# A change to a kernel

A Trainium2 kernel in Tile for eight cores. Each change is traced through the code before it is run; then its result is given, and at the end why.

## The inputs

From the reference program:

~~~python
kernel_name = 'mk_adj_ffn_d1_adj_256_03cdb2'
~~~

The reference program's inputs, by name, type and shape, before any split over the cores:

~~~text
x: bfloat16 [4096, 256]
adj: bfloat16 [4096, 4096]
L0_gnn_W: bfloat16 [256, 256]
L0_gnn_a: bfloat16 [512, 1]
L0_gnn_w_ih: bfloat16 [768, 256]
L0_gnn_w_hh: bfloat16 [768, 256]
L0_gnn_b_ih: bfloat16 [768]
L0_gnn_b_hh: bfloat16 [768]
L0_ffn_gate_w: bfloat16 [256, 16]
L0_ffn_gate_b: bfloat16 [16]
L0_ffn_w1: bfloat16 [16, 256, 512]
L0_ffn_w2: bfloat16 [16, 256, 512]
L0_ffn_w3: bfloat16 [16, 512, 256]
~~~

## The kernel

This version passes the check below. Parts that the changes do not touch are left out, as marked.

~~~python
from contextlib import ExitStack
import concourse.tile as tile
import concourse.bass as bass
from concourse import mybir
from concourse import dve_ops
from concourse.masks import make_identity
BF = mybir.dt.bfloat16
F16 = mybir.dt.float16
F32 = mybir.dt.float32
I32 = mybir.dt.int32
U32 = mybir.dt.uint32
ALU = mybir.AluOpType
AF = mybir.ActivationFunctionType
ET = mybir.EngineType
AX = mybir.AxisListType
SH = ("core_a", "core_b", "hbm")
GROUPS = [list(range(8))]
SYNC = mybir.DependencyInfo(mybir.DependencyClass.Sync, mybir.DependencyReason.DATA)
def input_shard_spec():
    return {"x": (SH, None), "adj": (SH, None)}
def kernel(tc, ins, outs):
    nc = tc.nc
    V, A, PE, GP, SP = nc.vector, nc.scalar, nc.tensor, nc.gpsimd, nc.sync
    T4 = range(4)
    def spool(name):
        return tc.sbuf_pool(name=name, bufs=1, reuse_waits="tile")
    chain = []
    def big_dma(out, in_, depth, after=None):
        i = SP.dma_start(out=out, in_=in_)
        if after is not None:
            tc.add_manual_dep(i.ins, after.ins.name, SYNC, reason="behind the exchange")
        if len(chain) >= depth:
            tc.add_manual_dep(i.ins, chain[-depth].ins.name, SYNC, reason="bounded queue")
        chain.append(i)
        return i
    with ExitStack() as top:
        P = top.enter_context(spool("P"))
        psum = top.enter_context(tc.psum_pool(name="ps", bufs=1))
# ... lines 39 to 46 stand in the diff
        SP.dma_start(out=ar[:], in_=ins["L0_gnn_a"].rearrange("(c p) o -> c (p o)", p=128))
        zc = P.tile([128, 1], F32, name="zc")
        V.memset(zc[:], 0.0)
        wrm = P.tile([128, 1], F32, name="wrm")
        A.activation(out=wrm[:], in_=zc[:], func=AF.Exp)
        idb = P.tile([128, 128], BF, name="idb")
        make_identity(nc, idb[:])
        onesb = P.tile([128, 128], BF, name="onesb")
        V.memset(onesb[:], 1.0)
        onesf = P.tile([128, 128], F32, name="onesf")
        V.memset(onesf[:], 1.0)
        mhalf = P.tile([128, 4], F32, name="mhalf")
        V.memset(mhalf[:], -0.5)
        idf = P.tile([128, 128], F32, name="idf")
        V.tensor_copy(idf[:], idb[:])
        tri = P.tile([128, 128], BF, name="tri")
        u16 = P.tile([16, 4, 16], F32, name="u16")
        iota = P.tile([128, 1024], F16, name="iota")
# ... lines 65 to 71 stand in the diff
        GP.iota(iota[:], pattern=[[1, 1024]], base=0, channel_multiplier=0, allow_small_or_imprecise_dtypes=True)
        GP.iota(iot4[:], pattern=[[0, 4], [1, 16]], base=0, channel_multiplier=0, allow_small_or_imprecise_dtypes=True)
        e7 = P.tile([128, 7], BF, name="e7")
        V.memset(e7[:], 0.0)
        V.memset(e7[:, 2:5], 1.0)
        selA = P.tile([1, 7], BF, name="selA")
        selB = P.tile([1, 7], BF, name="selB")
        V.memset(selA[:], 0.0)
        V.memset(selA[:, 0:2], 1.0)
        V.memset(selB[:], 0.0)
        V.memset(selB[:, 5:7], 1.0)
        bih = P.tile([1, 768], BF, name="bih")
        bhh = P.tile([1, 768], BF, name="bhh")
        beta = P.tile([7, 1], F32, name="beta")
        V.tensor_scalar(out=beta[:], in0=idf[0:7, 3:4], scalar1=-2.0, scalar2=1.0, op0=ALU.mult, op1=ALU.add)
        xTb = P.tile([128, 2, 512], BF, name="xTb")
        r7 = P.tile([7, 512], BF, name="r7")
        mv = P.tile([128, 4, 2], F32, name="mv")
        std = P.tile([128, 4], F32, name="std")
# ... lines 91 to 97 stand in the diff
        hp = P.tile([128, 4, 256], BF, name="hp")
        gwf = P.tile([128, 2, 16], F32, name="gwf")
        gbf = P.tile([128, 16], F32, name="gbf")
        cgf = P.tile([128, 16], F32, name="cgf")
        gb = P.tile([128, 16], BF, name="gb")
        gw = P.tile([128, 2, 16], BF, name="gw")
# ... lines 104 to 110 stand in the diff
            a2 = pool.tile([128, 2, 512], BF, name="w2_%d" % e)
            a3 = pool.tile([128, 4, 256], BF, name="w3_%d" % e)
            big_dma(a1[:], ins["L0_ffn_w1"][e].rearrange("(k p) h -> p k h", p=128), 4)
            big_dma(a2[:], ins["L0_ffn_w2"][e].rearrange("(k p) h -> p k h", p=128), 4)
            big_dma(a3[:], ins["L0_ffn_w3"][e].rearrange("(k p) o -> p k o", p=128), 4)
# ... lines 116 to 142 stand in the diff
            for kf in range(2):
# ... lines 144 to 167 stand in the diff
                for kf in range(2):
                    PE.matmul(psm[:, kd * 2:kd * 2 + 2], lhsT=WT[:, kf, kd, :], rhs=acol[:, kf:4:2], start=(kf == 0), stop=(kf == 1))
            M7 = S.tile([128, 4, 7], BF, name="M7")
# ... lines 171 to 186 stand in the diff
                PE.matmul(psm[:, 16:18], lhsT=onesb[:], rhs=wax[:, kd, 2 * h:2 * h + 2], start=(kd + h == 0), stop=(kd + h == 2))
            for t in T4:
                for (kd, h) in q4:
                    PE.matmul(psm[:, 32 + t * 2:34 + t * 2], lhsT=xTb[:, kd, t * 128:(t + 1) * 128], rhs=wax[:, kd, 2 * h:2 * h + 2], start=(kd + h == 0), stop=(kd + h == 2))
            mc = S.tile([128, 4, 2], F32, name="mc")
            V.tensor_tensor(out=mc[:], in0=mv[:, :, 0:1].broadcast_to([128, 4, 2]), in1=psm[:, 16:18].rearrange("p (t o) -> p t o", t=1).broadcast_to([128, 4, 2]), op=ALU.mult)
            sd = S.tile([128, 4, 2], F32, name="sd")
            V.tensor_tensor(out=mc[:], in0=psm[:, 32:40].rearrange("p (t o) -> p t o", t=4), in1=mc[:], op=ALU.subtract)
            rstv = rstd[:].rearrange("p (t o) -> p t o", o=1)
            V.tensor_tensor(out=sd[:], in0=mc[:], in1=rstv.broadcast_to([128, 4, 2]), op=ALU.mult)
            def corr_rows(ps_ap, n, dst):
# ... lines 198 to 220 stand in the diff
                return bb(4 + turn2[0] % 2)
            def mask_group(g):
                c = g // 2
                pt = tbank()
                for jj in range(2):
# ... lines 226 to 274 stand in the diff
            Tt = {}
            def ts(g):
                Tt[g] = S.tile([128, 1024], BF, name="T", tag="T", bufs=5)
                for jj in range(2):
# ... lines 279 to 299 stand in the diff
                    PE.matmul(prz[t][:], lhsT=xTb[:, k, tok], rhs=whhT[:, k, 0:512], start=(k == 0), stop=False)
                PE.matmul(prz[t][:], lhsT=r7[:, tok], rhs=Crz[:], start=False, stop=False)
            def hidden_n(t):
                tok = slice(t * 128, (t + 1) * 128)
                pg = bk[2 + t // 2][:, (t % 2) * 256:(t % 2) * 256 + 256]
                for k in range(2):
# ... lines 306 to 395 stand in the diff
            nm2 = S.tile([128, 4], F32, name="nm2")
            ve2 = S.tile([128, 4], F32, name="ve2")
            rs2 = S.tile([128, 4], F32, name="rs2")
            x1T = [th[t][:, 0:256].rearrange("p (k i) -> p k i", k=2) for t in T4]
            def gate_scores(t):
                for k in range(2):
                    PE.transpose(prz[t][:, k * 128:(k + 1) * 128], x1[:, t, k * 128:(k + 1) * 128], idf[:])
                A.activation(out=th[t][:, 0:256], in_=prz[t][:, 0:256], func=AF.Copy)
                V.bn_stats(out=st2[:, t, :], in_=x1[:, t, :])
                V.bn_aggr(out=mv2[:, t, :], in_=st2[:, t, :])
                V.tensor_scalar(out=ve2[:, t:t + 1], in0=mv2[:, t, 1:2], scalar1=1e-5, scalar2=None, op0=ALU.add)
                GP.tensor_tensor(out=rs2[:, t:t + 1], in0=ve2[:, t:t + 1], in1=mhalf[:, 0:1], op=ALU.pow)
                V.tensor_scalar(out=nm2[:, t:t + 1], in0=mv2[:, t, 0:1], scalar1=-1.0, scalar2=None, op0=ALU.mult)
            def gate_pick(t):
                for k in range(2):
                    PE.matmul(prz[t][:, 256:272], lhsT=x1T[t][:, k, :], rhs=gwf[:, k, :], start=(k == 0), stop=(k == 1))
                V.scalar_tensor_tensor(out=lg[:, t, :], in0=cgf[:], scalar=nm2[:, t:t + 1], in1=prz[t][:, 256:272], op0=ALU.mult, op1=ALU.add)
                V.scalar_tensor_tensor(out=lg[:, t, :], in0=lg[:, t, :], scalar=rs2[:, t:t + 1], in1=gbf[:], op0=ALU.mult, op1=ALU.add)
                V.max(t8[:, t, :], lg[:, t, :])
# ... lines 415 to 460 stand in the diff
            load_expert(S2, e)
        ss_pool = tc.sbuf_pool(name="B1", bufs=1, reuse_waits="tile")
        with ss_pool as S3, tc.manual_schedule(engines={ET.PE}):
            e12 = S2.tile([128, 4, 2], F32, name="e12")
            V.tensor_copy(e12[:], i8[:, :, 0:2])
            oh1 = S2.tile([128, 4, 16], BF, name="oh1")
            oh2 = S2.tile([128, 4, 16], BF, name="oh2")
            oh = S2.tile([128, 4, 16], BF, name="oh")
            V.tensor_tensor(out=oh1[:], in0=iot4[:], in1=e12[:, :, 0:1].broadcast_to([128, 4, 16]), op=ALU.is_equal)
            V.tensor_tensor(out=oh2[:], in0=iot4[:], in1=e12[:, :, 1:2].broadcast_to([128, 4, 16]), op=ALU.is_equal)
            V.tensor_tensor(out=oh[:], in0=oh1[:], in1=oh2[:], op=ALU.add)
            pr, pc, po = bk[0], bk[1], bk[6]
            for t in T4:
                PE.matmul(pc[0:16, 0:128], lhsT=oh[:, t, :], rhs=onesb[:], start=(t == 0), stop=(t == 3))
            cT = S2.tile([16, 128], F32, name="cT")
            V.tensor_copy(cT[:], pc[0:16, 0:128])
            PE.matmul(pr[:, 0:64], lhsT=tri[:], rhs=oh[:].rearrange("p t e -> p (t e)"), start=True, stop=False)
            for t in range(1, 4):
                for t2 in range(t):
                    PE.matmul(pr[:, t * 16:(t + 1) * 16], lhsT=onesb[:], rhs=oh[:, t2, :], start=False, stop=False)
            PE.matmul(pr[:, 0:64], lhsT=cT[:], rhs=u16[:].rearrange("p t e -> p (t e)"), start=False, stop=True)
            pm = S2.tile([128, 2, 4, 16], F32, name="pm")
            prv = pr[:, 0:64].rearrange("p (t e) -> p t e", t=4)
            V.tensor_tensor(out=pm[:, 0], in0=prv, in1=oh1[:], op=ALU.mult)
            V.tensor_tensor(out=pm[:, 1], in0=prv, in1=oh2[:], op=ALU.mult)
            pos = S2.tile([128, 2, 4], F32, name="pos")
            V.reduce_sum(out=pos[:], in_=pm[:], axis=AX.X)
            PE.matmul(po[0:1, 0:16], lhsT=cT[:, 0:1], rhs=idf[0:16, 0:16], start=True, stop=True)
            PE.matmul(po[0:1, 16:32], lhsT=cT[:, 0:1], rhs=u16[:, 0, :], start=True, stop=True)
            ci = P.tile([1, 32], I32, name="ci")
            V.tensor_scalar(out=ci[:, 0:16], in0=po[0:1, 0:16], scalar1=1.0, scalar2=None, op0=ALU.max)
            V.tensor_copy(ci[:, 16:32], po[0:1, 16:32])
            xg = S2.tile([128, 2, 1280], BF, name="xg")
            GP.memset(xg[:, :, 1024:1280], 0.0)
            yT = S2.tile([128, 2, 1280], BF, name="yT")
            Gs = S2.tile([128, 8, 512], BF, name="Gs")
            Sd = S2.tile([128, 4, 2, 1024], BF, name="Sd")
            Ss = S3.tile([128, 4, 1024], BF, name="Ss")
            dgg = S2.tile([128, 4, 2, 128], BF, name="dgg")
            pxg = [bk[2], bk[3], bk[4], bk[5]]
            gd = S2.tile([128, 4], F32, name="gd")
            V.tensor_tensor(out=gd[:], in0=t8[:, :, 0], in1=t8[:, :, 1], op=ALU.subtract)
            gt = S2.tile([128, 4], F32, name="gt")
            A.activation(out=gt[:], in_=gd[:], func=AF.Tanh, scale=0.5)
            g12 = S2.tile([128, 2, 4], F32, name="g12")
            for t in T4:
                for o in range(2):
                    V.tensor_scalar(out=Sd[:, t, o, :], in0=iota[:], scalar1=pos[:, o, t:t + 1], scalar2=None, op0=ALU.is_equal)
                if t > 0:
                    V.tensor_tensor(out=Ss[:, t, :], in0=Sd[:, t, 0, :], in1=Sd[:, t, 1, :], op=ALU.add)
                srcs = [Sd[:, t, 0, :], Sd[:, t, 1, :]] if t == 0 else [Ss[:, t, :]]
                for i, src in enumerate(srcs):
                    for c in range(2):
                        for d in range(2):
                            PE.matmul(pxg[c * 2 + d][:], lhsT=xnb[:, t, d * 128:(d + 1) * 128], rhs=src[:, c * 512:(c + 1) * 512], start=(t == 0 and i == 0), stop=(t == 3))
            for c in range(2):
                for d in range(2):
                    if d == 0:
                        A.activation(out=xg[:, d, c * 512:(c + 1) * 512], in_=pxg[c * 2 + d][:], func=AF.Copy)
                    else:
                        V.tensor_copy(xg[:, d, c * 512:(c + 1) * 512], pxg[c * 2 + d][:])
            V.tensor_scalar(out=g12[:, 0, :], in0=gt[:], scalar1=0.5, scalar2=0.5, op0=ALU.mult, op1=ALU.add)
            V.tensor_scalar(out=g12[:, 1, :], in0=gt[:], scalar1=-0.5, scalar2=0.5, op0=ALU.mult, op1=ALU.add)
            for t in T4:
                for o in range(2):
                    GP.tensor_scalar(out=dgg[:, t, o, :], in0=idb[:], scalar1=g12[:, o, t:t + 1], scalar2=None, op0=ALU.mult)
        S = top.enter_context(spool("B2"))
        cn, of = [], []
        def load_sizes(q):
            cn.extend(nc.values_load_multi_w_load_instructions(ci[0:1, 4 * q:4 * q + 4], engines=[ET.PE, ET.Activation, ET.DVE], min_val=1, max_val=256, skip_runtime_bounds_check_because="bounded by construction")[1])
            of.extend(nc.values_load_multi_w_load_instructions(ci[0:1, 16 + 4 * q:20 + 4 * q], engines=[ET.Activation, ET.DVE], min_val=0, max_val=1024, skip_runtime_bounds_check_because="bounded by construction")[1])
            for e in range(4 * q, 4 * q + 4):
                PE.move_shape([PE.shape_register(e), PE.shape_register(16 + e)], [[(1, cn[e]), (1, 1), (1, 1), (1, 1)], [(2, cn[e]), (1, 1), (1, 1), (1, 1)]])
                A.move_shape([A.shape_register(e)], [[(1, cn[e] * 2), (1, 1), (1, 1), (1, 1)]])
                V.move_shape([V.shape_register(e)], [[(1, cn[e] * 2), (1, 1), (1, 1), (1, 1)]])
        units = [(e, hf) for e in range(16) for hf in range(2)]
        xes, hids, ytile = {}, {}, {}
        turn = [0]
        def yg_bank():
            turn[0] += 1
            return bk[6 + turn[0] % 2]
        def front(u):
# ... lines 543 to 546 left out
            sp, sa_, sv = PE.shape_register(e), A.shape_register(e), V.shape_register(e)
            if hf == 0:
                xes[e] = S.tile([128, 2, 256], BF, name="xe", tag="xe", bufs=3)
                V.tensor_copy(xes[e][:], xg[:, :, bass.ds(of[e], 256)])
            xe = xes[e]
            hs = [bk[u % 3], bk[3 + u % 3]]
# ... lines 553 to 557 left out
            s1 = S.tile([128, 512], BF, name="s1", tag="s1", bufs=3)
            hid = S.tile([128, 512], BF, name="hid", tag="hid", bufs=4)
            A.activation(out=s1[:].shape_from_register(sa_), in_=hs[0][:].shape_from_register(sa_), func=AF.Silu)
            V.custom_op(dve_ops.TENSOR_MUL_SAT, out=hid[:].shape_from_register(sv), in0=s1[:].shape_from_register(sv), in1=hs[1][:].shape_from_register(sv), s0=3.3e38, s1=-3.3e38)
            hids[u] = hid
        def back(u):
# ... lines 564 to 573 left out
            if hf == 1:
                if e % 3 == 2:
                    V.tensor_copy(yT[:, :, bass.ds(of[e], 256)], y)
                else:
                    A.activation(out=yT[:, :, bass.ds(of[e], 256)], in_=y, func=AF.Copy)
        def return_map(m):
            pg = yg_bank()
            for t in T4:
                for o in range(2):
                    PE.matmul(pg[:, t * 128:(t + 1) * 128], lhsT=Sd[:, t, o, m * 128:(m + 1) * 128], rhs=dgg[:, t, o, :], start=(o == 0), stop=(o == 1))
            if m % 2 == 0:
                A.activation(out=Gs[:, m, :], in_=pg[:], func=AF.Copy)
# ... lines 586 to 596 left out
        for m4 in range(2):
            for mm in range(4):
                m = m4 * 4 + mm
                for db in range(2):
                    PE.transpose(bb(m4)[:, mm * 256 + db * 128: mm * 256 + (db + 1) * 128], yT[:, db, m * 128:(m + 1) * 128], idb[:])
            if m4 == 0:
                A.activation(out=ys[:, 0:4, :].rearrange("p m d -> p (m d)"), in_=bb(0), func=AF.Copy)
            else:
                V.tensor_copy(ys[:, 4:8, :].rearrange("p m d -> p (m d)"), bb(1))
        oall = S.tile([128, 4, 8, 256], BF, name="oall")
        with tc.collective(replica_groups=GROUPS, shared_outs=[oall[:]], sems=4) as cc:
            for t in T4:
                pot = bk[2 + t]
# ... lines 610 to 612 left out
                V.tensor_tensor(out=outl[:], in0=pot[:, 0:256], in1=x1[:, t, :], op=ALU.add)
                inc = cc.remote_dma_broadcast_einops(oall[:, t], outl[:], remote_sem=cc.sems[t], repeat="R p d -> S p R d")
                cc.wait_inc(cc.sems[t], inc, acquire=[oall[:, t]])
        for t in T4:
            SP.dma_start(out=outs[0].rearrange("(r t p) d -> t p r d", p=128, t=4)[t], in_=oall[:, t])
~~~

## The check

Each version is built for the chip and then run in the instruction-level simulator with its race detector on. The run must end, and the outputs must be finite and agree with the reference within bounds. A version can fail by a data race, a semaphore race, a deadlock, NaN or inf, wrong values, a read of memory that it has not written, or a refusal by the build. The simulator fills memory that was never written with NaN and refuses most reads of bytes that still belong to an earlier tile. Tile gives a tile its slot at its first write; tiles of one tag take their slots in the order in which the code first writes them, while other ready work may be reordered; a deadlock over slots is found when the kernel is built. The race detector takes semaphore waits and drains, with what follows from them, as order. Queue order serves between TensorE's matmuls and transposes, except in the row-tile case below; on another engine it does not order a compute instruction's write after an earlier compute instruction's read, whatever the distance. It also counts as data races, when nothing orders them, two engines on one PSUM bank and 32-partition quadrant, reads included; two matmuls from different row tiles of one tiling mode into one bank and quadrant; and two Pool instructions in which different Q7 cores both read or both write the same 16 partitions, the cores being counted from each operand's start partition. A wait on an engine's compute instruction covers its earlier compute instructions. Most reads of SBUF or PSUM bytes last written under another tensor's name are refused, padding included.

## Change 1, to the kernel above

~~~diff
--- before.py
+++ after.py
@@ -39,8 +39,8 @@
         bk = [psum.tile([128, 512], F32, name="bk%d" % i) for i in range(8)]
         def bb(i):
             return bk[i][:].bitcast(BF)
-        xt = P.tile([128, 4, 256], BF, name="xt")
-        SP.dma_start(out=xt[:], in_=ins["x"].rearrange("(t p) d -> p t d", p=128))
+        xt = P.tile([128, 4, 260], BF, name="xt")
+        SP.dma_start(out=xt[:, :, 0:256], in_=ins["x"].rearrange("(t p) d -> p t d", p=128))
         Wt = P.tile([128, 2, 256], BF, name="Wt")
         A.dma_start(out=Wt[:], in_=ins["L0_gnn_W"].rearrange("(k p) f -> p k f", p=128))
         ar = P.tile([4, 128], BF, name="ar")
@@ -65,7 +65,6 @@
         iot4 = P.tile([128, 4, 16], F32, name="iot4")
         Crz = P.tile([7, 512], BF, name="Crz")
         Cn = P.tile([7, 256], BF, name="Cn")
-        Cw = P.tile([7, 256], BF, name="Cw")
         Bn = P.tile([2, 256], BF, name="Bn")
         GP.affine_select(out=tri[:], in_=onesb[:], pattern=[[1, 128]], compare_op=ALU.is_gt, fill=0.0, base=0, channel_multiplier=-1)
         GP.affine_select(out=u16[:], in_=onesf[0:16, 0:64].rearrange("p (t e) -> p t e", t=4), pattern=[[0, 4], [1, 16]], compare_op=ALU.is_gt, fill=0.0, base=0, channel_multiplier=-1)
@@ -91,7 +90,7 @@
         rstd = P.tile([128, 4], F32, name="rstd")
         hrs = P.tile([128, 4], F32, name="hrs")
         h32 = P.tile([128, 4, 256], F32, name="h32")
-        wihT = P.tile([128, 2, 768], BF, name="wihT")
+        wcT = P.tile([128, 2, 768], BF, name="wcT")
         whhT = P.tile([128, 2, 768], BF, name="whhT")
         ghn = P.tile([128, 4, 256], F32, name="ghn")
         x1 = P.tile([128, 4, 256], F32, name="x1")
@@ -104,7 +103,7 @@
         t8 = P.tile([128, 4, 8], F32, name="t8")
         i8 = P.tile([128, 4, 8], U32, name="i8")
         xnb = P.tile([128, 4, 256], BF, name="xnb")
-        NE1 = 8
+        NE1 = 11
         wts = {}
         def load_expert(pool, e):
             a1 = pool.tile([128, 2, 512], BF, name="w1_%d" % e)
@@ -116,27 +115,27 @@
             wts[e] = (a1, a2, a3)
         ALLM = {ET.PE, ET.Activation, ET.DVE, ET.Pool, ET.SP}
         with spool("Aa") as S, tc.manual_schedule(engines=ALLM):
-            dall = S.tile([32, 128], F32, name="dall")
-            wha = S.tile([128, 8, 4 * 257], BF, name="wha")
-            dl = S.tile([4, 128], F32, name="dl")
-            whl = S.tile([128, 4, 257], BF, name="whl")
+            dall = S.tile([32, 256], F32, name="dall")
+            xall = S.tile([128, 8, 4 * 260], BF, name="xall")
+            dl = S.tile([4, 256], F32, name="dl")
             wih = S.tile([128, 6, 256], BF, name="wih")
             whh = S.tile([128, 6, 256], BF, name="whh")
+            wihT = S.tile([128, 2, 768], BF, name="wihT")
             adjp = {}
             def load_adj(c, after=None):
-                adjp[c] = S.tile([128, 4, 512], BF, name="adjp", tag="adjp", bufs=4)
+                adjp[c] = S.tile([128, 4, 512], BF, name="adjp", tag="adjp", bufs=5)
                 return big_dma(adjp[c][:], ins["adj"].rearrange("(t p) j -> p t j", p=128)[:, :, c * 512:(c + 1) * 512], 2, after)
+            SP.dma_start(out=bhh[:], in_=ins["L0_gnn_b_hh"].rearrange("(o f) -> o f", o=1))
+            SP.dma_start(out=bih[:], in_=ins["L0_gnn_b_ih"].rearrange("(o f) -> o f", o=1))
+            big_dma(whh[:], ins["L0_gnn_w_hh"].rearrange("(c p) d -> p c d", p=128), 2)
             for c in range(3):
                 load_adj(c)
-            big_dma(whh[:], ins["L0_gnn_w_hh"].rearrange("(c p) d -> p c d", p=128), 2)
-            big_dma(wih[:], ins["L0_gnn_w_ih"].rearrange("(c p) d -> p c d", p=128), 2)
-            SP.dma_start(out=bhh[:], in_=ins["L0_gnn_b_hh"].rearrange("(o f) -> o f", o=1))
-            SP.dma_start(out=bih[:], in_=ins["L0_gnn_b_ih"].rearrange("(o f) -> o f", o=1))
-            SP.dma_start(out=Bn[:], in_=ins["L0_gnn_b_ih"].rearrange("(o f) -> (o f)", o=1)[512:768].partition_broadcast(2))
             def fill(n):
                 for _ in range(n):
-                    PE.matmul(bk[5][:, 0:128], lhsT=onesb[:], rhs=onesb[:], start=True, stop=True)
-            fill(18)
+                    PE.matmul(bk[7][:, 0:128], lhsT=onesb[:], rhs=onesb[:], start=True, stop=True)
+            for q in range(8):
+                PE.matmul(bk[6 + q // 4][:, (q % 4) * 128:(q % 4 + 1) * 128], lhsT=onesb[:], rhs=onesb[:], start=True, stop=True)
+            fill(10)
             for k in range(2):
                 for t in T4:
                     PE.transpose(bb(0)[:, k * 512 + t * 128: k * 512 + (t + 1) * 128], xt[:, t, k * 128:(k + 1) * 128], idb[:])
@@ -144,24 +143,20 @@
                 for kd in range(2):
                     PE.transpose(bb(1)[:, (kf * 2 + kd) * 128:(kf * 2 + kd + 1) * 128], Wt[:, kd, kf * 128:(kf + 1) * 128], idb[:])
             PE.transpose(bb(1)[:, 512:516], ar[:], idb[0:4, 0:4])
-            pcw = bk[3]
-            for k in range(2):
-                PE.matmul(pcw[0:7, 0:256], lhsT=e7[:], rhs=Wt[:, k, :], start=(k == 0), stop=(k == 1))
             st = S.tile([128, 4, 6], F32, name="st")
             for t in T4:
-                V.bn_stats(out=st[:, t, :], in_=xt[:, t, :])
+                V.bn_stats(out=st[:, t, :], in_=xt[:, t, 0:256])
             for t in T4:
                 V.bn_aggr(out=mv[:, t, :], in_=st[:, t, :])
             ve = S.tile([128, 4], F32, name="ve")
             V.tensor_scalar(out=ve[:], in0=mv[:, :, 1], scalar1=1e-5, scalar2=None, op0=ALU.add)
             GP.tensor_tensor(out=rstd[:], in0=ve[:], in1=mhalf[:], op=ALU.pow)
-            GP.memset(whl[:, :, 256:257], 1.0)
-            A.activation(out=xTb[:, 0, :], in_=bb(0)[:, 0:512], func=AF.Copy)
             WT = S.tile([128, 2, 2, 128], BF, name="WT")
             acol = S.tile([128, 4], BF, name="acol")
-            A.activation(out=xTb[:, 1, :], in_=bb(0)[:, 512:1024], func=AF.Copy)
+            A.activation(out=xTb[:, 0, :], in_=bb(0)[:, 0:512], func=AF.Copy)
             A.activation(out=acol[:], in_=bb(1)[:, 512:516], func=AF.Copy)
             A.activation(out=WT[:].rearrange("p a b d -> p (a b d)"), in_=bb(1)[:, 0:512], func=AF.Copy)
+            A.activation(out=xTb[:, 1, :], in_=bb(0)[:, 512:1024], func=AF.Copy)
             psm = bk[2]
             fill(9)
             for kd in range(2):
@@ -171,16 +166,18 @@
             nm = S.tile([128, 4, 1], F32, name="nm")
             V.tensor_scalar(out=nm[:], in0=mv[:, :, 0:1], scalar1=-1.0, scalar2=None, op0=ALU.mult)
             V.tensor_copy(M7[:, :, 2:4], nm[:].broadcast_to([128, 4, 2]))
-            V.tensor_tensor(out=M7[:, :, 4:5], in0=nm[:], in1=M7[:, :, 2:3], op=ALU.subtract)
             wax = S.tile([128, 2, 4], BF, name="wax")
             pwv = psm[:, 0:4].rearrange("p (k o) -> p k o", k=2)
             V.tensor_copy(wax[:, :, 0:2], pwv)
             V.tensor_tensor(out=wax[:, :, 2:4], in0=pwv, in1=wax[:, :, 0:2], op=ALU.subtract)
+            V.tensor_tensor(out=M7[:, :, 4:5], in0=nm[:], in1=M7[:, :, 2:3], op=ALU.subtract)
             V.tensor_tensor(out=std[:], in0=ve[:], in1=rstd[:], op=ALU.mult)
             stdv = std[:].rearrange("p (t o) -> p t o", o=1)
             V.tensor_copy(M7[:, :, 0:1], stdv)
             V.tensor_tensor(out=M7[:, :, 1:2], in0=stdv, in1=M7[:, :, 0:1], op=ALU.subtract)
-            V.tensor_copy(M7[:, :, 5:7], M7[:, :, 0:2])
+            GP.tensor_copy(M7[:, :, 5:7], M7[:, :, 0:2])
+            GP.tensor_copy(xt[:, :, 256:258], M7[:, :, 0:2])
+            GP.tensor_copy(xt[:, :, 258:260], M7[:, :, 3:5])
             fill(6)
             q4 = [(kd, h) for kd in range(2) for h in range(2)]
             for (kd, h) in q4:
@@ -198,23 +195,22 @@
                 tmp = S.tile([7, n], BF, name="crt", tag="crt", bufs=1)
                 A.activation(out=tmp[:], in_=ps_ap, func=AF.Copy, scale=beta[:])
                 V.scalar_tensor_tensor(out=dst, in0=ps_ap, scalar=idf[0:7, 3:4], in1=tmp[:], op0=ALU.mult, op1=ALU.add)
-            fill(7)
             PE.transpose(psm[0:4, 64:192], sd[:, :, 1], idf[:])
-            V.tensor_copy(dl[:], psm[0:4, 64:192])
-            corr_rows(pcw[0:7, 0:256], 256, Cw[:])
-            for t in T4:
-                PE.transpose(bb(3)[0:7, 512 + t * 128: 512 + (t + 1) * 128], M7[:, t, :], idb[:])
-            coll = tc.collective(replica_groups=GROUPS, shared_outs=[dall[:], wha[:]], sems=2)
+            PE.transpose(psm[0:4, 192:320], rstd[:], idf[:])
+            V.tensor_copy(dl[:], psm[0:4, 64:320])
+            coll = tc.collective(replica_groups=GROUPS, shared_outs=[dall[:], xall[:]], sems=2)
             cc = coll.__enter__()
             dsem, wsem = cc.sems
             inc = cc.remote_dma_broadcast_einops(dall[:], dl[:], remote_sem=dsem, repeat="R p f -> S (R p) f")
+            incx = cc.remote_dma_broadcast_einops(xall[:], xt[:].rearrange("p t f -> p (t f)"), remote_sem=wsem, repeat="R p c -> S p R c")
             cc.wait_inc(dsem, inc, acquire=[dall[:]], expected_ns=2500)
-            V.tensor_copy(r7[:], bb(3)[0:7, 512:1024])
+            cc.wait_inc(wsem, incx, acquire=[xall[:]], expected_ns=9000)
+            coll.__exit__(None, None, None)
             V.tensor_scalar(out=hrs[:], in0=rstd[:], scalar1=0.5, scalar2=None, op0=ALU.mult)
             dgs = S.tile([128, 4, 128], F32, name="dgs")
             for t in T4:
-                GP.tensor_scalar(out=dgs[:, t, :], in0=idf[:], scalar1=sd[:, t, 0:1], scalar2=None, op0=ALU.mult)
-            masks = []
+                V.tensor_scalar(out=dgs[:, t, :], in0=idf[:], scalar1=sd[:, t, 0:1], scalar2=None, op0=ALU.mult)
+            masks = {}
             turn2 = [0]
             def tbank():
                 turn2[0] += 1
@@ -226,49 +222,57 @@
                     for ti in T4:
                         lo = ((g % 2) * 2 + jj) * 128
                         PE.transpose(pt[:, jj * 512 + ti * 128: jj * 512 + ti * 128 + 128], adjp[c][:, ti, lo:lo + 128], idb[:])
-                mk = S.tile([128, 1024], BF, name="mk%d" % g)
+                mk = S.tile([128, 1024], BF, name="mk", tag="mk", bufs=8)
                 A.activation(out=mk[:], in_=pt, func=AF.Sign)
-                masks.append(mk)
-            pw = [bk[6], bk[7]]
-            def pwt(t):
-                return pw[t // 2][:, (t % 2) * 256:(t % 2) * 256 + 256]
-            for t in T4:
-                for k in range(2):
-                    PE.matmul(pwt(t), lhsT=xTb[:, k, t * 128:(t + 1) * 128], rhs=Wt[:, k, :], start=(t % 2 == 0 and k == 0), stop=False)
-            for t in T4:
-                PE.matmul(pwt(t), lhsT=r7[:, t * 128:(t + 1) * 128], rhs=Cw[:], start=False, stop=(t % 2 == 1))
+                masks[g] = mk
+            def weight_t(src, dst, k):
+                pt = tbank()
+                for c in range(6):
+                    PE.transpose(pt[:, c * 128:(c + 1) * 128], src[:, c, k * 128:(k + 1) * 128], idb[:])
+                A.activation(out=dst[:, k, :], in_=pt[:, 0:768], func=AF.Copy)
+            for t in T4:
+                PE.transpose(bb(3)[0:7, 512 + t * 128: 512 + (t + 1) * 128], M7[:, t, :], idb[:])
+            V.tensor_copy(r7[:], bb(3)[0:7, 512:1024])
+            weight_t(whh, whhT, 0)
+            weight_t(whh, whhT, 1)
+            PE.matmul(bk[0][:], lhsT=onesf[:], rhs=dgs[:].rearrange("p t i -> p (t i)"), start=True, stop=True)
+            mask_group(0)
+            for (bq, lo, n) in ((bk[2], 0, 512), (bk[3], 512, 256)):
+                for k in range(2):
+                    PE.matmul(bq[0:7, 0:n], lhsT=e7[:], rhs=whhT[:, k, lo:lo + n], start=(k == 0), stop=False)
+                if n == 512:
+                    PE.matmul(bq[0:7, 0:n], lhsT=selA[:], rhs=bih[:, lo:lo + n], start=False, stop=False)
+                PE.matmul(bq[0:7, 0:n], lhsT=selB[:], rhs=bhh[:, lo:lo + n], start=False, stop=True)
+            corr_rows(bk[3][0:7, 0:256], 256, Cn[:])
             mx = S.tile([32, 2], F32, name="mx")
             dg = S.tile([32, 64], F32, name="dg")
             D = S.tile([128, 2], F32, name="D")
-            V.tensor_reduce(out=mx[:, 0:1], in_=dall[:], axis=AX.X, op=ALU.max)
+            V.tensor_reduce(out=mx[:, 0:1], in_=dall[:, 0:128], axis=AX.X, op=ALU.max)
             V.tensor_scalar(out=dg[:, 0:32], in0=idf[0:32, 0:32], scalar1=mx[:, 0:1], scalar2=None, op0=ALU.mult)
-            V.tensor_scalar(out=whl[:, 2, 0:256], in0=pwt(2), scalar1=rstd[:, 2:3], scalar2=None, op0=ALU.mult)
-            last = None
-            for t in (0, 1, 3):
-                last = A.activation(out=whl[:, t, 0:256], in_=pwt(t), func=AF.Copy, scale=rstd[:, t:t + 1])
-            inc = cc.remote_dma_broadcast_einops(wha[:], whl[:].rearrange("p t f -> p (t f)"), remote_sem=wsem, repeat="R p c -> S p R c")
-            cc.wait_inc(wsem, inc, acquire=[wha[:]], expected_ns=9000)
-            coll.__exit__(None, None, None)
-            mask_group(0)
             pmx = bk[1]
             PE.matmul(pmx[:, 0:32], lhsT=onesf[0:32, :], rhs=dg[:, 0:32], start=True, stop=True)
-            PE.transpose(pmx[:, 64:96], dall[:], idf[0:32, 0:32])
-            PE.matmul(bk[0][:], lhsT=onesf[:], rhs=dgs[:].rearrange("p t i -> p (t i)"), start=True, stop=True)
+            PE.transpose(pmx[:, 64:96], dall[:, 0:128], idf[0:32, 0:32])
+            PE.transpose(pmx[:, 96:128], dall[:, 128:256], idf[0:32, 0:32])
             V.tensor_reduce(out=D[:, 0:1], in_=pmx[:, 0:32], axis=AX.X, op=ALU.max)
             rl = S.tile([128, 512], F32, name="rl")
             V.tensor_scalar(out=rl[:], in0=bk[0][:], scalar1=D[:, 0:1], scalar2=0.0, op0=ALU.add, op1=ALU.max)
             dd = S.tile([128, 32], F32, name="dd")
             V.tensor_scalar(out=dd[:], in0=pmx[:, 64:96], scalar1=D[:, 0:1], scalar2=None, op0=ALU.subtract)
             Rb = S.tile([128, 512], BF, name="Rb")
+            Gj = S.tile([128, 32], F32, name="Gj")
+            Aj = S.tile([128, 32], F32, name="Aj")
             A.activation(out=Rb[:], in_=rl[:], func=AF.Exp, scale=-0.8)
-            Gj = S.tile([128, 32], F32, name="Gj")
             A.activation(out=Gj[:], in_=dd[:], func=AF.Exp, scale=0.2)
-            Aj = S.tile([128, 32], F32, name="Aj")
             A.activation(out=Aj[:], in_=dd[:], func=AF.Exp)
-            load_adj(3, after=last)
+            V.tensor_tensor(out=Gj[:], in0=Gj[:], in1=pmx[:, 96:128], op=ALU.mult)
+            V.tensor_tensor(out=Aj[:], in0=Aj[:], in1=pmx[:, 96:128], op=ALU.mult)
+            load_adj(3)
+            load_adj(4)
+            big_dma(wih[:], ins["L0_gnn_w_ih"].rearrange("(c p) d -> p c d", p=128), 2)
+            SP.dma_start(out=Bn[:], in_=ins["L0_gnn_b_ih"].rearrange("(o f) -> (o f)", o=1)[512:768].partition_broadcast(2))
             SP.dma_start(out=gb[:], in_=ins["L0_ffn_gate_b"].rearrange("(o f) -> (o f)", o=1).partition_broadcast(128))
             SP.dma_start(out=gw[:], in_=ins["L0_ffn_gate_w"].rearrange("(k p) e -> p k e", p=128))
-            for c in range(4, 8):
+            for c in range(5, 8):
                 load_adj(c)
             for e in range(NE1):
                 load_expert(P, e)
@@ -279,21 +283,16 @@
                     jt = 2 * g + jj
                     V.tensor_scalar(out=Tt[g][:, jj * 512:(jj + 1) * 512], in0=Rb[:], scalar1=Gj[:, jt:jt + 1], scalar2=Aj[:, jt:jt + 1], op0=ALU.mult, op1=ALU.max)
             def tt(g):
-                eng = GP if g in (1, 3, 5, 8, 10, 12) else V
+                eng = GP if g % 3 == 1 else V
                 eng.tensor_tensor(out=masks[g][:], in0=Tt[g][:], in1=masks[g][:], op=ALU.mult)
             acc = [bk[0], bk[1], bk[6], bk[7]]
-            def attend(g, tiles):
+            prz = [bk[2], bk[3], bk[4], bk[5]]
+            def attend(g, first, last):
                 for jj in range(2):
                     jt = 2 * g + jj
                     R, t = jt // 4, jt % 4
-                    for ti in tiles:
-                        PE.matmul(acc[ti][:, 0:257], lhsT=masks[g][:, jj * 512 + ti * 128: jj * 512 + (ti + 1) * 128], rhs=wha[:, R, t * 257:(t + 1) * 257], start=(jt == 0), stop=(jt == 31))
-            def weight_t(src, dst, k):
-                pt = tbank()
-                for c in range(6):
-                    PE.transpose(pt[:, c * 128:(c + 1) * 128], src[:, c, k * 128:(k + 1) * 128], idb[:])
-                A.activation(out=dst[:, k, :], in_=pt[:, 0:768], func=AF.Copy)
-            prz = [bk[2], bk[3], bk[4], bk[5]]
+                    for ti in T4:
+                        PE.matmul(acc[ti][:, 0:260], lhsT=masks[g][:, jj * 512 + ti * 128: jj * 512 + (ti + 1) * 128], rhs=xall[:, R, t * 260:(t + 1) * 260], start=(first and jj == 0), stop=(last and jj == 1))
             def hidden_rz(t):
                 tok = slice(t * 128, (t + 1) * 128)
                 for k in range(2):
@@ -306,90 +305,89 @@
                     PE.matmul(pg, lhsT=xTb[:, k, tok], rhs=whhT[:, k, 512:768], start=(k == 0), stop=False)
                 PE.matmul(pg, lhsT=r7[:, tok], rhs=Cn[:], start=False, stop=True)
                 A.activation(out=ghn[:, t, :], in_=pg, func=AF.Copy, scale=hrs[:, t:t + 1])
+            def fold(kd):
+                for kf in range(2):
+                    PE.matmul(bk[2][:], lhsT=WT[:, kf, kd, :], rhs=wihT[:, kf, 0:512], start=(kf == 0), stop=(kf == 1))
+                for kf in range(2):
+                    PE.matmul(bk[3][:, 0:256], lhsT=WT[:, kf, kd, :], rhs=wihT[:, kf, 512:768], start=(kf == 0), stop=(kf == 1))
+                A.activation(out=wcT[:, kd, 0:512], in_=bk[2][:], func=AF.Copy)
+                A.activation(out=wcT[:, kd, 512:768], in_=bk[3][:, 0:256], func=AF.Copy)
             def h_rows(t):
-                GP.tensor_scalar(out=h32[:, t, :], in0=xt[:, t, :], scalar1=mv[:, t, 0:1], scalar2=rstd[:, t:t + 1], op0=ALU.subtract, op1=ALU.mult)
-            ts(0)
-            tt(0)
+                GP.tensor_scalar(out=h32[:, t, :], in0=xt[:, t, 0:256], scalar1=mv[:, t, 0:1], scalar2=rstd[:, t:t + 1], op0=ALU.subtract, op1=ALU.mult)
             mask_group(1)
-            h_rows(0)
-            h_rows(1)
-            ts(1)
             mask_group(2)
-            tt(1)
-            ts(2)
-            weight_t(whh, whhT, 0)
-            weight_t(whh, whhT, 1)
-            tt(2)
-            mask_group(3)
-            ts(3)
-            for (bq, lo, n) in ((bk[2], 0, 512), (bk[3], 512, 256)):
-                for k in range(2):
-                    PE.matmul(bq[0:7, 0:n], lhsT=e7[:], rhs=whhT[:, k, lo:lo + n], start=(k == 0), stop=False)
-                if n == 512:
-                    PE.matmul(bq[0:7, 0:n], lhsT=selA[:], rhs=bih[:, lo:lo + n], start=False, stop=False)
-                PE.matmul(bq[0:7, 0:n], lhsT=selB[:], rhs=bhh[:, lo:lo + n], start=False, stop=True)
-            tt(3)
-            ts(4)
-            mask_group(4)
+            for g in range(3):
+                ts(g)
+                tt(g)
             corr_rows(bk[2][0:7, 0:512], 512, Crz[:])
-            corr_rows(bk[3][0:7, 0:256], 256, Cn[:])
-            tt(4)
-            mask_group(5)
-            ts(5)
-            tt(5)
-            ts(6)
-            for t in T4:
-                hidden_n(t)
-            ts(7)
-            ts(8)
-            h_rows(2)
-            h_rows(3)
-            weight_t(wih, wihT, 0)
-            weight_t(wih, wihT, 1)
-            hidden_rz(0)
-            hidden_rz(1)
-            GP.tensor_copy(gwf[:], gw[:])
-            GP.tensor_copy(gbf[:], gb[:])
-            for g in range(16):
-                attend(g, (0, 1, 2))
-                if g + 6 < 16:
-                    mask_group(g + 6)
-                    tt(g + 6)
-                if g + 9 < 16:
-                    ts(g + 9)
+            order = [0, 2, 1] + list(range(3, 16))
+            for i, g in enumerate(order):
+                attend(g, i == 0, i == 15)
+                if i + 3 < 16:
+                    mask_group(i + 3)
+                    ts(i + 3)
+                    tt(i + 3)
+                if i in (2, 3, 4, 5):
+                    hidden_n(i - 2)
+                if i in (3, 6, 9, 12):
+                    h_rows(i // 3 - 1)
+                if i in (7, 8):
+                    weight_t(wih, wihT, i - 7)
+                if i in (10, 11):
+                    fold(i - 10)
+                if i == 12:
+                    GP.tensor_copy(gwf[:], gw[:])
+                    GP.tensor_copy(gbf[:], gb[:])
+                    for k in range(2):
+                        PE.matmul(bk[3][:, 496:512], lhsT=onesb[:], rhs=gw[:, k, :], start=(k == 0), stop=(k == 1))
+                    V.tensor_copy(cgf[:], bk[3][:, 496:512])
+                if i in (13, 14, 15):
+                    hidden_rz(i - 13)
+            hidden_rz(3)
             def many(shape, dt, nm):
                 return [S.tile(shape, dt, name="%s%d" % (nm, t)) for t in T4]
             rden = S.tile([128, 4], F32, name="rden")
+            red = S.tile([128, 4, 2], F32, name="red")
             hpT = many([128, 2, 128], BF, "hpT")
-            th = many([128, 512], F32, "th")
-            q1 = many([128, 256], F32, "q1")
-            nn = many([128, 256], F32, "nn")
-            xs = many([128, 256], F32, "xs")
+            def quarter(nm):
+                w = S.tile([128, 4, 512], BF, name=nm, tag="adjp", bufs=5)[:].rearrange("p a b -> p (a b)").bitcast(F32)
+                return w
+            wa_, wb_ = quarter("thA"), quarter("thB")
+            th = [w[:, i * 512:(i + 1) * 512] for w in (wa_, wb_) for i in range(2)]
+            q1, nn, xs = [[w[:, i * 256:(i + 1) * 256] for i in T4] for w in (quarter("q1"), quarter("nn"), quarter("xs"))]
+            for t in T4:
+                V.tensor_reduce(out=red[:, t, :], in_=acc[t][:, 256:260].rearrange("p (a b) -> p a b", b=2), axis=AX.X, op=ALU.add)
+            V.reciprocal(rden[:], red[:, :, 0])
+            V.tensor_tensor(out=rden[:], in0=rden[:], in1=std[:], op=ALU.mult)
+            V.tensor_tensor(out=red[:, :, 1], in0=red[:, :, 1], in1=rden[:], op=ALU.mult)
             def gru_head(t):
-                V.reciprocal(rden[:, t:t + 1], acc[t][:, 256:257])
-                V.tensor_tensor(out=rden[:, t:t + 1], in0=rden[:, t:t + 1], in1=std[:, t:t + 1], op=ALU.mult)
-                A.activation(out=hp[:, t, :], in_=acc[t][:, 0:256], func=AF.Copy, scale=rden[:, t:t + 1])
+                if t % 2:
+                    A.activation(out=hp[:, t, :], in_=acc[t][:, 0:256], func=AF.Identity, scale=rden[:, t:t + 1], bias=red[:, t, 1:2])
+                else:
+                    V.tensor_scalar(out=hp[:, t, :], in0=acc[t][:, 0:256], scalar1=rden[:, t:t + 1], scalar2=red[:, t, 1:2], op0=ALU.mult, op1=ALU.add)
                 tpv = acc[t][:, 264:392].bitcast(BF)
                 for k in range(2):
                     PE.transpose(tpv[:, k * 128:(k + 1) * 128], hp[:, t, k * 128:(k + 1) * 128], idb[:])
-                V.tensor_copy(hpT[t][:].rearrange("p k i -> p (k i)"), tpv)
+                if t % 2:
+                    A.activation(out=hpT[t][:].rearrange("p k i -> p (k i)"), in_=tpv, func=AF.Copy)
+                else:
+                    V.tensor_copy(hpT[t][:].rearrange("p k i -> p (k i)"), tpv)
             def gru_a(t):
                 for k in range(2):
-                    PE.matmul(prz[t][:], lhsT=hpT[t][:, k, :], rhs=wihT[:, k, 0:512], start=False, stop=(k == 1))
+                    PE.matmul(prz[t][:], lhsT=hpT[t][:, k, :], rhs=wcT[:, k, 0:512], start=False, stop=(k == 1))
                 PE.matmul(acc[t][:, 0:256], lhsT=r7[0:2, t * 128:(t + 1) * 128], rhs=Bn[:], start=True, stop=False)
                 for k in range(2):
-                    PE.matmul(acc[t][:, 0:256], lhsT=hpT[t][:, k, :], rhs=wihT[:, k, 512:768], start=False, stop=(k == 1))
-                A.activation(out=th[t][:, 0:256], in_=prz[t][:, 0:256], func=AF.Tanh, scale=hrs[:, t:t + 1])
-                A.activation(out=th[t][:, 256:512], in_=prz[t][:, 256:512], func=AF.Tanh, scale=hrs[:, t:t + 1])
+                    PE.matmul(acc[t][:, 0:256], lhsT=hpT[t][:, k, :], rhs=wcT[:, k, 512:768], start=False, stop=(k == 1))
+                A.activation(out=th[t], in_=prz[t][:], func=AF.Tanh, scale=hrs[:, t:t + 1])
             def gru_b(t):
-                V.scalar_tensor_tensor(out=q1[t][:], in0=th[t][:, 0:256], scalar=1.0, in1=ghn[:, t, :], op0=ALU.add, op1=ALU.mult)
-                V.scalar_tensor_tensor(out=q1[t][:], in0=acc[t][:, 0:256], scalar=rstd[:, t:t + 1], in1=q1[t][:], op0=ALU.mult, op1=ALU.add)
-                A.activation(out=nn[t][:], in_=q1[t][:], func=AF.Tanh)
+                V.scalar_tensor_tensor(out=q1[t], in0=th[t][:, 0:256], scalar=1.0, in1=ghn[:, t, :], op0=ALU.add, op1=ALU.mult)
+                V.scalar_tensor_tensor(out=q1[t], in0=acc[t][:, 0:256], scalar=rstd[:, t:t + 1], in1=q1[t], op0=ALU.mult, op1=ALU.add)
+                A.activation(out=nn[t], in_=q1[t], func=AF.Tanh)
             def gru_c(t):
-                GP.tensor_tensor(out=xs[t][:], in0=nn[t][:], in1=xt[:, t, :], op=ALU.add)
-                V.tensor_tensor(out=q1[t][:], in0=h32[:, t, :], in1=nn[t][:], op=ALU.subtract)
-                V.scalar_tensor_tensor(out=q1[t][:], in0=th[t][:, 256:512], scalar=1.0, in1=q1[t][:], op0=ALU.add, op1=ALU.mult)
-                V.scalar_tensor_tensor(out=x1[:, t, :], in0=q1[t][:], scalar=0.5, in1=xs[t][:], op0=ALU.mult, op1=ALU.add)
+                GP.tensor_tensor(out=xs[t], in0=nn[t], in1=xt[:, t, 0:256], op=ALU.add)
+                V.tensor_tensor(out=q1[t], in0=h32[:, t, :], in1=nn[t], op=ALU.subtract)
+                V.scalar_tensor_tensor(out=q1[t], in0=th[t][:, 256:512], scalar=1.0, in1=q1[t], op0=ALU.add, op1=ALU.mult)
+                V.scalar_tensor_tensor(out=x1[:, t, :], in0=q1[t], scalar=0.5, in1=xs[t], op0=ALU.mult, op1=ALU.add)
             lg = S.tile([128, 4, 16], F32, name="lg")
             st2 = S.tile([128, 4, 6], F32, name="st2")
             mv2 = S.tile([128, 4, 2], F32, name="mv2")
@@ -415,46 +413,31 @@
                 V.max_index(i8[:, t, :], t8[:, t, :], lg[:, t, :])
             def normed(t):
                 V.tensor_scalar(out=xnb[:, t, :], in0=x1[:, t, :], scalar1=mv2[:, t, 0:1], scalar2=rs2[:, t:t + 1], op0=ALU.subtract, op1=ALU.mult)
-            def rest(a, b):
-                for g in range(a, b):
-                    attend(g, (3,))
-            rest(0, 3)
-            hidden_rz(2)
-            gru_head(0)
-            gru_head(1)
-            rest(3, 5)
+            for t in T4:
+                gru_head(t)
             gru_a(0)
-            gru_head(2)
             gru_a(1)
-            rest(5, 7)
             gru_b(0)
             gru_a(2)
             gru_b(1)
-            for k in range(2):
-                PE.matmul(bk[5][:, 496:512], lhsT=onesb[:], rhs=gw[:, k, :], start=(k == 0), stop=(k == 1))
             gru_c(0)
-            V.tensor_copy(cgf[:], bk[5][:, 496:512])
+            gru_a(3)
             gru_b(2)
-            rest(7, 11)
+            gate_scores(0)
             gru_c(1)
-            gate_scores(0)
-            hidden_rz(3)
-            rest(11, 16)
-            gru_head(3)
-            gru_c(2)
+            gru_b(3)
             gate_scores(1)
             gate_pick(0)
-            gru_a(3)
+            gru_c(2)
             gate_scores(2)
             gate_pick(1)
-            gru_b(3)
+            gru_c(3)
+            gate_scores(3)
             gate_pick(2)
             normed(0)
-            gru_c(3)
-            gate_scores(3)
             normed(1)
+            gate_pick(3)
             normed(2)
-            gate_pick(3)
             normed(3)
         S2 = top.enter_context(spool("B"))
         for e in range(NE1, 16):
~~~

### Trace

1. Hunks in order.
   - `xt` grows to 260 columns. `Cw` goes. `wihT` moves to pool Aa and `wcT` takes its place in P. `NE1` goes 8 to 11.
   - `dall` and `dl` widen to 256, `xall` replaces `wha`, `whl` goes, and tag `adjp` has 5 slots.
   - DMAs are reordered and `fill` targets bk[7], with eight opening matmuls over bk[6] and bk[7].
   - The `pcw` block goes. Pool copies fill M7[5:7] and xt[256:260].
   - psm gets a second transpose; both broadcasts are issued together with `xt` as the payload; `dgs` moves to V.
   - Masks use tag `mk` with 8 slots. `weight_t`, r7, Cn and Crz are resequenced. Gj and Aj are multiplied by pmx[96:128].
   - `attend` covers four tiles of 260 columns in an `order` loop. `fold` is new. Scratch `th`, `q1`, `nn`, `xs` comes from tag `adjp`. The GRU tail is reordered.

2. Who writes xt[256:260] before the broadcast? M7 columns 0 and 1 are std high and low, 2 and 3 are bf16 of -mean, and 4 is its remainder. `GP.tensor_copy(xt[:, :, 256:258], M7[:, :, 0:2])` and the copy from `M7[:, :, 3:5]` fill all four columns of each t. V writes column 4 and columns 0:2 earlier in the code. The DMA fills 0:256. All 1040 elements sent are written under xt's name, and later uses of xt only read.

3. Shapes of the exchange: dl is [4,256], repeated over 8 ranks as (R p) = 32 rows, matching dall. xt flattened is [128,1040], and xall is [128,8,1040]. psm[0:4,64:192] and psm[0:4,192:320] are adjacent, so the one copy of 64:320 gives sd in the first half and rstd in the second. Each is written before the copy.

4. Could issuing two broadcasts before two waits mix semaphores? `dsem` serves dall alone and `wsem` xall alone. The Trainium skill warns of two transfers in flight sharing one semaphore; here each has its own. Exit comes after both waits. Every core sends both before waiting, so a stall on the wait cannot hold a peer's send back. `dgs` moved to V, so the work before `mx` does not need the waiting engine.

5. Is the arithmetic the same? The weight becomes max(Rb·Gj, Aj)·rstd_j, since both terms are scaled by pmx[96:128], the transpose of dall[128:256]; rstd is positive. acc[0:256] is then the sum of w·rstd·x, columns 256+257 the sum of w·rstd·std = w, and 258+259 the sum of -w·rstd·mean. `red[:, t, :]` sums the pairs. rden = std_i/den, red1 = red1·rden, and hp = acc·rden + red1: the averaged normalised row times std_i. That agrees with the later scaling by hrs and rstd.

6. Does `fold` put W in correctly? WT[:, kf, kd, :] is the transpose of the Wt block, with f on partitions and d on columns. As lhsT against wihT[:, kf] it sums over f, giving out[d, gate]. With kf 0 and 1 accumulated, wcT[:, kd] is W times wih transposed. hpT has d on partitions, so `gru_a` contracts d with wcT. wihT halves are written at i=7 and 8; fold runs at 10 and 11.

7. Loop by hand.
   - Before it, masks and T for 0, 1, 2 exist. i=0: attend(0), then group 3. i=1: attend(2). i=2: attend(1), the Pool product, then group 5.
   - i=12: attend(12), group 15. i=15: attend(15) with last=True.
   - Groups with g%3==1 are multiplied on Pool, all others on V; each is traced before its attend.
   - The ninth `mk`, group 8, comes at i=5 and needs mk0, last read at i=0. T has 5 slots and each is consumed by the `tt` that follows. No cycle over slots.

8. `adjp`: c=5 needs c=0 released, after mask groups 0 and 1; c=6 needs groups 2 and 3; c=7 needs 4 and 5, traced at i=1 and i=2. Does anything those groups need stand behind the blocked SP DMA? They need adjp 0 to 2, already queued, and c=3 and c=4 sit before it. wih, gw and Bn also precede it; only experts follow. The queue drains.

9. The scratch then takes the same tag: thA, thB, q1, nn, xs are five tiles. The slots hold c=3 to 7, whose last reader is group 15 at i=12, before the first `gru_a`. Each is 4096 bytes, or 1024 F32: two th of 512, or four quarters of 256. gru_a writes each th before gru_b reads it; q1, nn and xs are each written before read. gate_scores overwrites th[0:256] after gru_b, while gru_c uses 256:512.

10. PSUM banks.
    - tbank uses banks 4 and 5, last at i=12. hidden_rz(0), (1), (2) take banks 2, 3, 4 at i=13 to 15, and (3) takes 5 after the loop.
    - Does anything start a group in those banks while rz is open? hidden_n ends at i=5, fold at 11, cgf at 12. gate_scores(t) follows gru_a(t) in its own bank. None does.
    - acc banks 0, 1, 6, 7: bank 0 held the rl operand and bank 1 pmx, both consumed by V on the way to the first T. attend starts each bank once, at i=0, jj=0.
    - After the last matmul, red reads 256:260, then the transpose uses 264:392 and a fresh start covers 0:256. The Trainium skill says a start clears bits, not data, so tpv survives; hpT is already copied out anyway.

11. bk[2] and bk[3] earlier: dl is copied from psm before the correction matmuls; r7 is copied from bb(3) before bk[3][0:7] is started. Crz is taken before hidden_n(0). `crt` has one slot, used by Cn then Crz in code order.

12. Legality: Gj and Aj products take one PSUM input each. Pool touches only SBUF. AF.Identity takes scale and bias as [128,1], which the Trainium skill allows. 260 F32 columns are 1040 bytes, inside one bank. pmx transposes all start at partition 0, hence one row tile.

13. Space while Aa is open: P gains 3 × 6144 = 18432, less about 480. Aa gains 4096 (adjp), 3072 (wihT) and about 1250, and loses 16384 (masks), 2056 (whl) and 20480 (scratch). Total falls by over 12 KB. Pool B has three experts fewer, offsetting P.

14. Forecast: no fault is established. The riskiest new access is the scratch sharing tag `adjp`; it is closed by group 15's `PE.transpose` at i=12, which precedes every first write. A remaining doubt is the pair of broadcasts ahead of their waits, covered by the separate semaphores. The version is expected to pass.

Verdict before the run: it passes the check (chance of passing: 80 in 100).

### Result

The version passed the check.

## Why change 1 passed

A near version read memory that it had not written, or went out of bounds:

~~~text
concourse.bass_interp.WorkerFailure: Worker process crashed during simulation: 1 (exit code 1), 2 (exit code 1), 3 (exit code 1), 4 (exit code 1), 5 (exit code 1), 6 (exit code 1), 7 (exit code 1), 8 (exit code 1)
Worker 1 raised RuntimeError: Attempt to read data for psum tensor bk6_106 (id: 7) accessed memory that's partially uninitialized
(The other workers' errors are in this exception's `raised`, and on stderr.)
~~~

From that version to this one:

~~~diff
--- before.py
+++ after.py
@@ -134,5 +134,7 @@
                 for _ in range(n):
                     PE.matmul(bk[7][:, 0:128], lhsT=onesb[:], rhs=onesb[:], start=True, stop=True)
-            fill(18)
+            for q in range(8):
+                PE.matmul(bk[6 + q // 4][:, (q % 4) * 128:(q % 4 + 1) * 128], lhsT=onesb[:], rhs=onesb[:], start=True, stop=True)
+            fill(10)
             for k in range(2):
                 for t in T4:
~~~

The place that could most easily break is the part of banks 6 and 7 that no later matmul writes before the experts. The old kernel covered both banks in full through `pwt(t)`, two tiles of 256 columns per bank; the change removes that. What remains before the experts writes, in `bk[6]`, only inside the columns of `acc[ti][:, 0:260]` and `acc[t][:, 264:392]`, so columns 260 to 263 and 392 to 511 stay unwritten.

The new loop over `bk[6 + q // 4][:, (q % 4) * 128:(q % 4 + 1) * 128]` writes 4 × 128 = 512 columns of each bank. The near version had `fill(18)` in its place, which touches only `bk[7][:, 0:128]`, and the run stopped on a read of `bk6` "partially uninitialized".

The message names no reading instruction. Likely it is the copy of `y` in `back`, from a bank of `yg_bank()`: the copy into `yT[:, :, bass.ds(of[e], 256)]` has fixed width, while the expert matmuls take a width of `cn[e]` from shape registers. The lines that define `y` are left out. The deciding rule, that a read may not touch unwritten PSUM, comes from the message and the stated check. The other new accesses hold as the printed lines order them.

On a chip. No chip run of this version is shown, and a pass in the simulator leaves that open.

The trace in hindsight. No step decided the real risk: step 1 lists "eight opening matmuls over bk[6] and bk[7]", yet no later step asks what they initialise, and step 10 follows those banks only through the attention and GRU. Step 14 therefore names the scratch on tag `adjp` as riskiest, where the near run broke on `bk6`. Step 4 is false in "does not need the waiting engine": `cc.wait_inc` without `block_collective` executes nothing and holds no engine; later accesses of `dall` or `xall` wait. Its separate-semaphore point stands. The recounted slots, bytes and loop trips agree with the code. The pass settles step 13's space and step 8's slot order for the build and simulator.

To carry over. When a change removes the only full-width write of a PSUM bank that later serves register-sized matmuls with fixed-width reads, look for what still writes every column. A matmul that seems to be mere filler may be that write.
